# A change to a kernel

A Trainium2 kernel in Tile for eight cores. Each change is traced through the code before it is run; then its result is given, and at the end why.

## The inputs

From the reference program:

~~~python
kernel_name = 'mk_xattn_seq_d2_seqx_r2_cbe095'
~~~

The reference program's inputs, by name, type and shape, before any split over the cores:

~~~text
x: bfloat16 [4, 1024, 512]
ctx_1024: bfloat16 [4, 64, 512]
fside_Bx16xSxS2_0: bfloat16 [4, 16, 1024, 64]
L0_xattn_wq: bfloat16 [512, 1024]
L0_xattn_bq: bfloat16 [1024]
L0_xattn_wk: bfloat16 [512, 1024]
L0_xattn_bk: bfloat16 [1024]
L0_xattn_wv: bfloat16 [512, 1024]
L0_xattn_bv: bfloat16 [1024]
L0_xattn_wo: bfloat16 [1024, 512]
L0_xattn_bo: bfloat16 [512]
L0_xattn_ln_g: bfloat16 [512]
L0_xattn_ln_b: bfloat16 [512]
L1_xattn_ln1_g: bfloat16 [512]
L1_xattn_ln1_b: bfloat16 [512]
L1_xattn_ln2_g: bfloat16 [512]
L1_xattn_ln2_b: bfloat16 [512]
L1_xattn_ln3_g: bfloat16 [512]
L1_xattn_ln3_b: bfloat16 [512]
L1_xattn_a1_wq: bfloat16 [512, 512]
L1_xattn_a1_wk: bfloat16 [512, 512]
L1_xattn_a1_wv: bfloat16 [512, 512]
L1_xattn_a1_wo: bfloat16 [512, 512]
L1_xattn_a1_bo: bfloat16 [512]
L1_xattn_a2_wq: bfloat16 [512, 512]
L1_xattn_a2_wk: bfloat16 [512, 512]
L1_xattn_a2_wv: bfloat16 [512, 512]
L1_xattn_a2_wo: bfloat16 [512, 512]
L1_xattn_a2_bo: bfloat16 [512]
L1_xattn_ff_w1: bfloat16 [512, 4096]
L1_xattn_ff_b1: bfloat16 [4096]
L1_xattn_ff_w2: bfloat16 [2048, 512]
L1_xattn_ff_b2: bfloat16 [512]
L1_xattn_d_q1: bfloat16 [1]
L1_xattn_d_k1: bfloat16 [1]
L1_xattn_d_v1: bfloat16 [1]
L1_xattn_d_w1: bfloat16 [1]
L1_xattn_d_q2: bfloat16 [1]
L1_xattn_d_k2: bfloat16 [1]
L1_xattn_d_v2: bfloat16 [1]
L1_xattn_d_w2: bfloat16 [1]
~~~

## The kernel

This version passes the check below. Parts that the changes do not touch are left out, as marked.

~~~python
import ml_dtypes
import numpy as np
import concourse.bass as bass
import concourse.tile as tile
from concourse import mybir
from concourse.libnrt import (
    TRN2_NUM_CORES_PER_NODE,
    PhysicalAddress,
    get_dma_mask_from_physical,
    logical_to_physical_core_id,
)
A = mybir.ActivationFunctionType
O = mybir.AluOpType
D = mybir.dt
X = mybir.AxisListType.X
BF = D.bfloat16
F16 = D.float16
F32 = D.float32
I16 = D.int16
NODE = TRN2_NUM_CORES_PER_NODE
SCALE = 32 ** -0.5
SAFE = 80.0
QK_MAX = 32 * 128 * 128
IDENT, IDENT2, NEG, HOT, INDK, IND16 = 0, 128, 256, 384, 448, 450
NCON = 1474
def input_shard_spec():
    bt = ("core_a", "core_b")
    return {
        "x": (bt, "hbm", None),
        "ctx_1024": (bt, None, None),
        "fside_Bx16xSxS2_0": (bt, None, "hbm", None),
    }
def _phys(logical, odd):
    return logical_to_physical_core_id(logical, odd, trn_type="TRN2")
# ... lines 35 to 47 left out
def kernel(tc: tile.TileContext, ins: dict, outs: list) -> None:
    nc = tc.nc
    V, S, T, G = nc.vector, nc.scalar, nc.tensor, nc.gpsimd
    L0 = {k[9:]: v for k, v in ins.items() if k.startswith("L0_xattn_")}
    L1 = {k[9:]: v for k, v in ins.items() if k.startswith("L1_xattn_")}
    groups = [list(range(8))]
    ctab = nc.inline_tensor(_consts())
    ET = mybir.EngineType
    with (
# ... lines 57 to 59 left out
        tc.tile_pool(name="dr", bufs=4, space=bass.MemoryType.DRAM) as dr,
# ... lines 61 to 63 left out
    ):
        turn = [0]
        def mtile(shape, dt=F32, bank=None):
            if bank is None:
                bank = turn[0]
                turn[0] ^= 1
            return psM.tile(shape, dt, tag=f"m{bank}", name=f"m{bank}")
        def atile(shape, dt=F32):
            return psA.tile(shape, dt, tag="a", name="a")
        def stile(shape, dt=F32):
            return psS.tile(shape, dt, tag="s", name="s")
        l0p = tc.sbuf_pool(name="l0w", bufs=1)
        l0w = l0p.__enter__()
        def load(out, in_):
            nc.sync.dma_start(out=out, in_=in_)
        def load_w(pool, ap, kt, n, name):
            t = big[name] if name in big else pool.tile([128, kt, n], BF, name=name)
            load(t[:], ap[:, :].rearrange("(k p) n -> p k n", p=128))
            return t
        vrow0 = cst.tile([24, 128], BF, name="vrow0")
        vrow1 = cst.tile([56, 128], BF, name="vrow1")
        def load_vec(dst, r0, ap, n):
            load(dst[r0:r0 + n, :], ap[:].rearrange("(r e) -> r e", e=128))
        big = {}
        for nm, shp in (("wq0", [128, 4, 1024]), ("wk0", [128, 4, 1024]), ("bias", [128, 16, 4, 64]),
                        ("wv0", [128, 4, 1024]), ("wo0", [128, 8, 512]), ("q0", [128, 8, 512]), ("xT", [128, 4, 512])):
            big[nm] = l0w.tile(shp, BF, name=nm)
        x_sb = l0w.tile([128, 4, 512], BF, name="x_sb")
        con = cst.tile([128, NCON], BF, name="con")
        ctx_sb = l0w.tile([64, 512], BF, name="ctx_sb")
        load(con[:, 0:450], ctab[:, 0:450])
        load(x_sb[:], ins["x"][0].rearrange("(p t) d -> p t d", t=4))
        load_vec(vrow0, 0, L0["bq"], 8)
        load_vec(vrow0, 8, L0["bk"], 8)
        load_vec(vrow0, 16, L0["bv"], 8)
        load(ctx_sb[:], ins["ctx_1024"][0])
        wq0 = load_w(l0w, L0["wq"], 4, 1024, "wq0")
        wk0 = load_w(l0w, L0["wk"], 4, 1024, "wk0")
        bias = big["bias"]
        fs = ins["fside_Bx16xSxS2_0"][0].rearrange("h (p t) k -> p h t k", t=4)
        for hh in range(2):
            load(bias[:, 8 * hh:8 * hh + 8], fs[:, 8 * hh:8 * hh + 8])
        load(con[:, 450:], ctab[:, 450:])
        dlr = cst.tile([1, 8], BF, name="dlr")
        dkeys = ["d_q1", "d_k1", "d_v1", "d_w1", "d_q2", "d_k2", "d_v2", "d_w2"]
        def load_d(i):
            load(dlr[0:1, i:i + 1], L1[dkeys[i]][:].unsqueeze(0))
        rows = cst.tile([128, 512], BF, name="rows")
        ones = cst.tile([128, 128], BF, name="ones")
        V.memset(ones[:], 1.0)
        brow = [(ones[32 * i:32 * i + 1, :], rows[32 * i:32 * i + 1, :]) for i in range(4)]
        def load_row(i, ap):
            load(rows[32 * i:32 * i + 1, :], ap[:].unsqueeze(0))
        wv0 = load_w(l0w, L0["wv"], 4, 1024, "wv0")
        load_row(0, L0["bo"])
        load_d(0)
        wo0 = load_w(l0w, L0["wo"], 8, 512, "wo0")
        gb0 = l0w.tile([128, 2, 512], BF, name="gb0")
        load(gb0[:, 0, :], L0["ln_g"][:].partition_broadcast(128))
        load(gb0[:, 1, :], L0["ln_b"][:].partition_broadcast(128))
        load_d(1)
        w1k = load_w(l0w, L1["a1_wk"], 4, 512, "w1k")
        load_vec(vrow1, 0, L1["ln1_g"], 4)
        load_vec(vrow1, 4, L1["ln1_b"], 4)
        load_d(2)
        load_d(3)
        w1v = load_w(l0w, L1["a1_wv"], 4, 512, "w1v")
        load_vec(vrow1, 8, L1["ln2_g"], 4)
        load_vec(vrow1, 12, L1["ln2_b"], 4)
        load_d(4)
        load_d(5)
        w1q = load_w(l0w, L1["a1_wq"], 4, 512, "w1q")
        load_vec(vrow1, 16, L1["ln3_g"], 4)
        load_vec(vrow1, 20, L1["ln3_b"], 4)
        load_d(6)
        load_d(7)
        w2k = load_w(l0w, L1["a2_wk"], 4, 512, "w2k")
        load_vec(vrow1, 24, L1["ff_b1"], 32)
        load_row(1, L1["a1_bo"])
        load_row(2, L1["a2_bo"])
        load_row(3, L1["ff_b2"])
        w2v = load_w(l0w, L1["a2_wv"], 4, 512, "w2v")
        w2o = load_w(l0w, L1["a2_wo"], 4, 512, "w2o")
        w2q = load_w(act, L1["a2_wq"], 4, 512, "w2q")
        w1o = load_w(act, L1["a1_wo"], 4, 512, "w1o")
        ident = con[:, IDENT:IDENT + 128]
        ident2 = con[:, IDENT2:IDENT2 + 128]
        negid = con[:, NEG:NEG + 128]
        indk = con[:, INDK:INDK + 2]
        ind16 = con[0:16, IND16:IND16 + 1024]
        def rstd_of(mv, eps):
            t = wk.tile([128, 8], F32, name="lnt", bufs=6)
            v, w, a = t[:, 0:1], t[:, 1:2], t[:, 3:4]
            ti = wk.tile([128, 2], D.int32, name="lni", bufs=6)
# ... lines 158 to 168 left out
        def rstd_n(var, eps, n):
            t = wk.tile([128, 5, n], F32, name="lnt2", bufs=4)
            ti = wk.tile([128, 2, n], D.int32, name="lni2", bufs=4)
# ... lines 172 to 184 left out
        def ln_stats(src, eps):
            st = wk.tile([128, 6], F32, name="st", bufs=6)
            V.bn_stats(st[:], src)
            mv = wk.tile([128, 2], F32, name="mv", bufs=6)
            V.bn_aggr(mv[:], st[:])
            return mv[:, 0:1], rstd_of(mv, eps)
        def transpose_aff(dst, src, nt, gcol, bcol, on_act=False, mt=None):
            p = (mt or mtile)([128, 4, nt, 128], BF)
            for d in range(4):
                for i in range(nt):
                    T.transpose(p[:, d, i, :], src[:, i, 128 * d:128 * d + 128], ident)
            for d in range(4):
                o, i_ = dst[:, d, 0:128 * nt], p[:, d].rearrange("p i q -> p (i q)")
                g, b = vec1[:, gcol + d:gcol + d + 1], vec1[:, bcol + d:bcol + d + 1]
                if on_act and d % 2:
                    S.activation(o, i_, A.Identity, bias=b, scale=g)
                else:
                    V.tensor_scalar(o, i_, g, b, op0=O.mult, op1=O.add)
        def quant(dst, src, i, on_act):
            shp = list(src.shape)
            n = int(np.prod(shp[1:]))
            q = wk.tile([shp[0], n], I16, name="q16", tag="q16", bufs=3)
            qv = q[:] if len(shp) == 2 else q[:].rearrange("p (a b) -> p a b", a=shp[1])
            if on_act:
                S.activation(qv, src, A.Identity, scale=inv[0:shp[0], i:i + 1])
            else:
                V.tensor_scalar(qv, src, inv[0:shp[0], i:i + 1], None, op0=O.mult)
            V.tensor_scalar(dst, qv, 127.0, -128.0, op0=O.min, op1=O.max)
        def bias_row(p, i, **kw):
            T.matmul(p, brow[i][0], brow[i][1], **kw)
        xT = big["xT"]
        n1 = l0w.tile([128, 4, 512], BF, name="n1")
        V.memset(n1[:, 0, :], 0.0)
        p = stile([128, 512])
        for i in range(8):
            T.matmul(p[:], n1[:, 0, 0:128], n1[:, 0, :], start=True, stop=True)
        for t in range(4):
            p = mtile([128, 4, 128], BF)
# ... lines 223 to 227 left out
        vec0 = cst.tile([128, 24], F32, name="vec0")
        V.tensor_copy(vec0[:], pv[:])
        bk8 = cst.tile([128, 8], F32, name="bk8")
        V.tensor_scalar(bk8[:], vec0[:, 8:16], 0.125, None, op0=O.mult)
        ctxT = cst.tile([128, 4, 64], BF, name="ctxT")
# ... lines 233 to 236 left out
        kbd = l0w.tile([128, 8, 128], BF, name="kbd")
        vbd = l0w.tile([128, 8, 128], BF, name="vbd")
        k2bd = act.tile([128, 4, 256], BF, name="k2bd")
        v2bd = l0w.tile([128, 4, 128], BF, name="v2bd")
        Oslow = act.tile([128, 4, 512], BF, name="Oslow")
# ... lines 242 to 244 left out
        def l0_q(c):
            p = atile([128, 512])
            for k in range(4):
                T.matmul(p[:], wq0[:, k, 128 * c:128 * c + 128], xT[:, k, :], start=k == 0, stop=k == 3)
            S.activation(q0[:, c, :], p[:], A.Identity, bias=vec0[:, c:c + 1])
        def ctx_proj(w, nch, p):
            for c in range(nch):
                for k in range(4):
                    T.matmul(p[:, c, :], w[:, k, 128 * c:128 * c + 128], ctxT[:, k, :], start=k == 0, stop=k == 3)
            return p
# ... lines 255 to 263 left out
        VW0 = l0w.tile([128, 8, 512], BF, name="VW0")
        def l0_values():
            p = ctx_proj(wv0, 8, mtile([128, 8, 64], bank=0))
            for j in range(2):
                sl = slice(64 * j, 64 * j + 64)
                V.tensor_tensor(vbd[sl, :, sl], p[sl, :, :], vec0[sl, 16:24].unsqueeze(2).to_broadcast([64, 8, 64]),
                                op=O.add)
            for c in range(8):
                p = atile([128, 512])
                T.matmul(p[:], vbd[:, c, :], wo0[:, c, :], start=True, stop=True)
                S.copy(VW0[:, c, :], p[:])
        vec1 = cst.tile([128, 56], F32, name="vec1")
        dl = cst.tile([128, 8], F32, name="dl")
        inv = cst.tile([128, 9], F32, name="inv")
        der = cst.tile([128, 7], F32, name="der")
        unsafe = cst.tile([1, 2], D.int32, name="unsafe")
        hot = cst.tile([128, 64], BF, name="hot")
        def scalars():
            pv = mtile([128, 56], BF, bank=1)
            T.transpose(pv[:], vrow1[:], ident[0:56, 0:56])
            V.tensor_copy(vec1[:], pv[:])
            pd = mtile([128, 8], bank=1)
            T.matmul(pd[:], ones[0:1, :], dlr[:], start=True, stop=True)
            V.tensor_copy(dl[:], pd[:])
            V.reciprocal(inv[:, 0:8], dl[:])
            for i in range(2):
                V.scalar_tensor_tensor(der[:, 2 * i:2 * i + 1], dl[:, 4 * i:4 * i + 1], SCALE,
                                       dl[:, 4 * i + 1:4 * i + 2], op0=O.mult, op1=O.mult)
                V.tensor_tensor(der[:, 2 * i + 1:2 * i + 2], dl[:, 4 * i + 2:4 * i + 3],
                                dl[:, 4 * i + 3:4 * i + 4], op=O.mult)
            V.tensor_scalar(der[:, 4:5], der[:, 1:2], float(2 ** 24), None, op0=O.mult)
            flg = cst.tile([128, 5], F32, name="flg")
            V.tensor_scalar(flg[:, 2:3], dl[:, 3:4], 1 / 255.4, None, op0=O.is_ge)
            for i in range(2):
                V.tensor_tensor(flg[:, 0:1], der[:, 2 * i:2 * i + 1], der[:, 2 * i:2 * i + 1], op=O.mult)
                V.tensor_scalar(flg[:, 3 + i:4 + i], flg[:, 0:1], (SAFE / QK_MAX) ** 2, None, op0=O.is_le)
            V.tensor_tensor(flg[:, 3:4], flg[:, 3:4], flg[:, 2:3], op=O.mult)
            V.tensor_scalar(unsafe[:], flg[0:1, 3:5], -1.0, 1.0, op0=O.mult, op1=O.add)
            V.tensor_tensor(der[:, 6:7], der[:, 2:3], flg[:, 4:5], op=O.mult)
            V.tensor_tensor(der[:, 5:6], der[:, 0:1], flg[:, 3:4], op=O.mult)
            V.tensor_scalar(inv[:, 8:9], dl[:, 3:4], -1.0, flg[:, 3:4], op0=O.add, op1=O.mult)
            V.tensor_scalar(inv[:, 8:9], inv[:, 8:9], 1.0, None, op0=O.add)
            V.tensor_scalar(hot[:], con[:, HOT:HOT + 64], inv[:, 8:9], None, op0=O.mult)
        x1 = act.tile([128, 4, 512], BF, name="x1")
        kvo = [act.tile([128, 2, 1024], BF, name=f"kvo{i}") for i in range(2)]
        kvp = [act.tile([128, 2, 1024], BF, name=f"kvp{i}") for i in range(2)]
        Qbd = [act.tile([128, 4, 4, 256], BF, name=f"Qbd{i}") for i in range(2)]
        for z in Qbd:
            G.memset(z[:], 0.0)
        st0 = [{} for _ in range(4)]
        def l0_scores(t):
            s = stile([128, 16, 64])
            sf = s[:].rearrange("p h k -> p (h k)")
            for n in range(2):
                T.matmul(sf[:, 512 * n:512 * n + 512], ident2, bias[:, 8 * n:8 * n + 8, t, :], start=True, stop=False)
                for c in range(4 * n, 4 * n + 4):
                    T.matmul(sf[:, 128 * c:128 * c + 128], q0[:, c, 128 * t:128 * t + 128], kbd[:, c, :],
                             start=False, stop=c == 4 * n + 3)
            mx = wk.tile([128, 16], BF, name="mx")
            V.tensor_reduce(mx[:], s[:], axis=X, op=O.max)
            st0[t].update(s=s, sf=sf, mx=mx)
        def l0_softmax(t):
            s, sf, mx = st0[t]["s"], st0[t]["sf"], st0[t]["mx"]
            pm = mtile([16, 128], bank=1)
            T.matmul(pm[:], mx[:], negid, start=True, stop=True)
            nm = wk.tile([16, 128], BF, name="nm")
            S.copy(nm[:], pm[:])
            for n in range(2):
                T.matmul(sf[:, 512 * n:512 * n + 512], nm[:], ind16[:, 512 * n:512 * n + 512], start=False, stop=True,
                         skip_group_check=True)
            e = l0w.tile([128, 16, 64], BF, name="e0", bufs=2)
            S.activation(e[:], s[:], A.Exp)
            sm = wk.tile([128, 16], F32, name="sm")
            V.tensor_reduce(sm[:], e[:], axis=X, op=O.add)
            rs = wk.tile([128, 16], F32, name="rs")
            V.reciprocal(rs[:], sm[:])
            pn = l0w.tile([128, 16, 64], BF, name="pn", bufs=2)
            G.tensor_tensor(pn[:], e[:], rs[:].unsqueeze(2).to_broadcast([128, 16, 64]), op=O.mult)
            st0[t]["pn"] = pn
        def l0_out(t):
            pnf = st0[t]["pn"][:].rearrange("p h k -> p (h k)")
            pt = mtile([128, 8, 128], BF, bank=0)
            for c in range(8):
                T.transpose(pt[:, c, :], pnf[:, 128 * c:128 * c + 128], ident)
            PT = l0w.tile([128, 8, 128], BF, name="PT", bufs=2)
            S.copy(PT[:], pt[:])
            p = atile([128, 512])
            T.matmul(p[:], ident, x_sb[:, t, :], start=True, stop=False)
            bias_row(p[:], 0, start=False, stop=False)
            for c in range(8):
                T.matmul(p[:], PT[:, c, :], VW0[:, c, :], start=False, stop=c == 7)
            st0[t]["p"] = p
        def l0_norm(hf):
            ts_ = (2 * hf, 2 * hf + 1)
            mv = wk.tile([128, 2, 2], F32, name="mvn", bufs=4)
            us = []
            for i, t in enumerate(ts_):
                p = st0[t]["p"]
                st = wk.tile([128, 6], F32, name="st", bufs=6)
                V.bn_stats(st[:], p[:])
                V.bn_aggr(mv[:, :, i], st[:])
                u = l0w.tile([128, 512], F32, name="u", bufs=2)
                V.scalar_tensor_tensor(u[:], p[:], mv[:, 0, i:i + 1], gb0[:, 0, :], op0=O.subtract, op1=O.mult)
                us.append(u)
            r = rstd_n(mv[:, 1, :], 1e-6, 2)
            mv = wk.tile([128, 2, 2], F32, name="mvn", bufs=4)
            for i, t in enumerate(ts_):
                V.scalar_tensor_tensor(x1[:, t, :], us[i][:], r[:, i:i + 1], gb0[:, 1, :], op0=O.mult, op1=O.add)
                st = wk.tile([128, 6], F32, name="st", bufs=6)
                V.bn_stats(st[:], x1[:, t, :])
                V.bn_aggr(mv[:, :, i], st[:])
            r = rstd_n(mv[:, 1, :], 1e-5, 2)
            for i, t in enumerate(ts_):
                V.tensor_scalar(n1[:, t, :], x1[:, t, :], mv[:, 0, i:i + 1], r[:, i:i + 1], op0=O.subtract, op1=O.mult)
        def proj_q(w, src, dst, i, wd, on_act, mt=None):
            n = 512 // wd
            for gp in range(4 // n):
                p = (mt or mtile)([128, n, wd])
                for gi in range(n):
                    g = n * gp + gi
                    for k in range(4):
                        T.matmul(p[:, gi, :], w[:, k, 128 * g:128 * g + 128], src[:, k, 0:wd], start=k == 0, stop=k == 3)
                quant(dst(gp), p[:].rearrange("p a b -> p (a b)"), i, on_act)
        def quant_big(dst, src, i):
            for h in range(2):
                sl = slice(512 * h, 512 * h + 512)
                quant(dst[:, sl], src[:, sl], i, True)
        def qkv_half(hf):
            hT = l0w.tile([128, 4, 256], BF, name="hT", bufs=2)
            transpose_aff(hT, n1[:, 2 * hf:2 * hf + 2, :], 2, 0, 4, True, mt=lambda *a: mtile(*a, bank=1))
            kv = kvo[hf]
            p = stile([128, 4, 256])
            for g in range(4):
                for k in range(4):
                    T.matmul(p[:, g, :], w1k[:, k, 128 * g:128 * g + 128], hT[:, k, :], start=k == 0, stop=k == 3)
            quant_big(kv[:, 0, :], p[:].rearrange("p a b -> p (a b)"), 1)
            p = stile([128, 2, 512])
            for i in range(2):
                for k in range(4):
                    T.matmul(p[:, i, :], hT[:, k, 128 * i:128 * i + 128], w1v[:, k, :], start=k == 0, stop=k == 3)
            quant_big(kv[:, 1, :].bitcast(F16), p[:].rearrange("p a b -> p (a b)"), 2)
            with tc.collective(replica_groups=groups, shared_outs=[kvp[hf][:]], sems=1,
                               alternate_barrier_sems=True) as cc:
                for arm in tc.SwitchCoreId([ET.Pool], n=4 * NODE):
                    odd = arm.node_id_4 & 1
                    me, peer = _phys(arm.logical, odd), _phys(arm.logical ^ 1, odd)
                    pa = PhysicalAddress.from_phys(peer)
                    mask = get_dma_mask_from_physical(me, peer)
                    assert mask == 0xFFFF
                    cc.remote_dma(kvp[hf][:].rearrange("p a b -> p (a b)"), kv[:].rearrange("p a b -> p (a b)"),
                                  remote_sem=cc.sems[0], pid=pa.pnc, routing_id=pa.rid, dma_engine_mask=mask)
                cc.wait_inc(cc.sems[0], 16, acquire=[kvp[hf][:]])
            st0[hf]["hT"] = hT
        def q_half(hf):
            p = stile([128, 4, 256])
            for g in range(4):
                for k in range(4):
                    T.matmul(p[:, g, :], w1q[:, k, 128 * g:128 * g + 128], st0[hf]["hT"][:, k, :],
                             start=k == 0, stop=k == 3)
            for gp in range(2):
                q = wk.tile([128, 2, 256], I16, name="q16", tag="q16", bufs=3)
                S.activation(q[:], p[:, 2 * gp:2 * gp + 2, :], A.Identity, scale=inv[:, 0:1])
                for j in range(4):
                    sl = slice(32 * j, 32 * j + 32)
                    V.tensor_scalar(Qbd[hf][sl, 2 * gp:2 * gp + 2, j, :], q[sl, :, :], 127.0, -128.0, op0=O.min, op1=O.max)
        VW2 = act.tile([128, 8, 512], BF, name="VW2")
        def cross_kv():
            k2 = l0w.tile([128, 4, 64], BF, name="k2")
            quant(k2[:], ctx_proj(w2k, 4, mtile([128, 4, 64]))[:], 5, True)
            v2 = l0w.tile([128, 4, 64], BF, name="v2")
            quant(v2[:], ctx_proj(w2v, 4, mtile([128, 4, 64]))[:], 6, True)
            for rb in range(4):
                sl = slice(32 * rb, 32 * rb + 32)
                G.tensor_copy(k2bd[sl, :, 64 * rb:64 * rb + 64], k2[sl, :, :])
                G.tensor_copy(v2bd[sl, :, 64 * (rb % 2):64 * (rb % 2) + 64], v2[sl, :, :])
            for g in range(4):
                for i in range(2):
                    p = atile([128, 512])
                    sl = slice(64 * i, 64 * i + 64)
                    T.matmul(p[:], v2bd[sl, g, :], w2o[sl, g, :], start=True, stop=True)
                    V.tensor_scalar(VW2[:, 2 * g + i, :], p[:], der[:, 3:4], None, op0=O.mult)
        l0_scores(0)
        l0_scores(1)
        l0_softmax(0)
        l0_values()
        l0_softmax(1)
        l0_scores(2)
        l0_out(0)
        l0_softmax(2)
        l0_scores(3)
        l0_out(1)
        l0_softmax(3)
        l0_norm(0)
        l0_out(2)
        scalars()
        l0_out(3)
        qkv_half(0)
        l0_norm(1)
        q_half(0)
        qkv_half(1)
        q_half(1)
        cross_kv()
        l0p.__exit__(None, None, None)
        ffp = tc.sbuf_pool(name="ffw", bufs=1, reuse_waits="tile")
        ffw = ffp.__enter__()
        pieces = [(0,), (1,), (2,), (3,)]
        w1 = ffw.tile([128, 4, 4096], BF, name="w1")
        w2 = ffw.tile([128, 16, 512], BF, name="w2")
        OTs = [ffw.tile([128, 4, 128 * len(tl)], BF, name=f"OT{i}") for i, tl in enumerate(pieces)]
        w1v_ = L1["ff_w1"][:, :].rearrange("(k p) n -> p k n", p=128)
        w2v_ = L1["ff_w2"][:, :].rearrange("(k p) n -> p k n", p=128)
        ffloads = []
        for c in (2048, 2560, 3072, 3584, 0, 512, 1024, 1536):
# ... lines 477 to 479 left out
        for f in ffloads:
            load(*f)
        kvs = [kvo[0], kvo[1], kvp[0], kvp[1]]
        rv, rv2 = [nc.values_load(unsafe[:, i:i + 1], engines=[ET.PE, ET.Activation, ET.DVE], min_val=0, max_val=1,
                                  skip_runtime_bounds_check_because="1 - a product of comparison results is 0 or 1")
                   for i in range(2)]
        def self_attn_true_max():
            for t in range(4):
                hf, c0 = t // 2, 128 * (t % 2)
                for g in range(4):
                    o = atile([128, 128])
                    for j in range(4):
                        sl = slice(32 * j, 32 * j + 32)
                        s = stile([128, 1024])
                        for cp in range(4):
                            T.matmul(s[:, 256 * cp:256 * cp + 256], Qbd[hf][sl, g, j, c0:c0 + 128],
                                     kvs[cp][sl, 0, 256 * g:256 * g + 256], start=True, stop=True)
                        m = wk.tile([128, 4], F32, name="smx")
                        V.tensor_reduce(m[:, 0:1], s[:], axis=X, op=O.max)
                        V.tensor_scalar(m[:, 1:2], m[:, 0:1], der[:, 0:1], -1.0, op0=O.mult, op1=O.mult)
                        e = ffw.tile([128, 1024], BF, name="se", tag="E", bufs=6)
                        S.activation(e[:], s[:], A.Exp, scale=der[:, 0:1], bias=m[:, 1:2], accum_out=m[:, 2:3])
                        V.reciprocal(m[:, 3:4], m[:, 2:3])
                        V.tensor_tensor(m[:, 3:4], m[:, 3:4], inv[:, 3:4], op=O.mult)
                        q = ffw.tile([128, 1024], I16, name="sq", tag="E", bufs=6)
                        V.tensor_scalar(q[:], e[:], m[:, 3:4], 255.0, op0=O.mult, op1=O.min)
                        P = ffw.tile([128, 1024], BF, name="sp", tag="E", bufs=6)
                        V.tensor_scalar(P[:], q[:], 0.0, None, op0=O.max)
                        pt = mtile([128, 8, 128], BF)
                        for c in range(8):
                            T.transpose(pt[:, c, :], P[:, 128 * c:128 * c + 128], ident)
                        PT = ffw.tile([128, 8, 128], F16, name="spt", tag="E", bufs=6)
                        V.tensor_copy(PT[:], pt[:])
                        for c in range(8):
                            v0 = 512 * (c % 2) + 32 * (4 * g + j)
                            T.matmul(o[sl, :], kvs[c // 2][:, 1, v0:v0 + 32].bitcast(F16), PT[:, c, :],
                                     start=c == 0, stop=c == 7)
                    V.tensor_scalar(Oslow[:, g, 128 * t:128 * t + 128], o[:], der[:, 1:2], None, op0=O.mult)
        with tc.If(rv > 0):
            self_attn_true_max()
        class Unit:
            def __init__(u, pi, g):
                u.pi, u.g, u.t = pi, g, pieces[pi][0]
                u.fast = pi == 3 and g > 1
            def scores(u, i):
                if i == 0:
                    u.E = ffw.tile([128, 8, 4, 128], BF, name="E", tag="E", bufs=6)
                s = stile([128, 2, 4, 128])
                q0_ = 128 * (u.t % 2)
                for ci in range(2):
                    k0 = 256 * u.g + 128 * ci
                    T.matmul(s[:, ci].rearrange("p j q -> p (j q)"), kvs[i][:, 0, k0:k0 + 128],
                             Qbd[u.t // 2][:, u.g, :, q0_:q0_ + 128], start=True, stop=True)
                S.activation(u.E[:, 2 * i:2 * i + 2], s[:], A.Exp, scale=der[:, 5:6])
            def sums(u, i):
                if i == 0:
                    u.su = atile([128, 64])
                for c in (2 * i, 2 * i + 1):
                    for b in range(2):
                        for j in range(4):
                            T.matmul(u.su[32 * j:32 * j + 32, :], hot[:, 32 * b:32 * b + 32],
                                     u.E[:, c, j, 64 * b:64 * b + 64], start=c == 0 and b == 0, stop=c == 7 and b == 1)
            def recips(u):
                u.rb = wk.tile([128, 64], BF, name="rb", bufs=3)
                with nc.allow_low_precision(reason="the weights are rounded to integers next"):
                    V.reciprocal(u.rb[:], u.su[:])
                u.R = ffw.tile([128, 4, 128], BF, name="R", tag="R", bufs=4)
                if not u.fast:
                    rd = dr.tile([128, 64], BF, name="rd")
                    load(rd[:], u.rb[:])
                    load(u.R[:], rd[:].rearrange("(j d) q -> j (d q)", d=32)[:, 0:128].partition_broadcast(128))
            def spread(u):
                p = mtile([128, 4, 128])
                for b in range(2):
                    for j in range(4):
                        r = IDENT + 32 * j + b
                        T.matmul(p[:, j, 64 * b:64 * b + 64], con[:, r:r + 1].to_broadcast([128, 128]), u.rb[:],
                                 start=True, stop=True)
                S.copy(u.R[:], p[:])
            def weights(u):
                for cp in (3, 0, 1, 2):
                    e = u.E[:, 2 * cp:2 * cp + 2]
                    on_pool = cp == 3 and not u.fast
                    (G if on_pool else V).tensor_tensor(e.bitcast(I16), e, u.R[:].unsqueeze(1)
                                                        .to_broadcast([128, 2, 4, 128]), op=O.mult)
# ... lines 565 to 579 left out
        def finish(ps, xout, nout):
            nt = len(ps)
            mv = wk.tile([128, 2, nt], F32, name="mvn", bufs=4)
            for i in range(nt):
                S.copy(xout[:, i, :], ps[i][:])
                st = wk.tile([128, 6], F32, name="st", bufs=6)
                V.bn_stats(st[:], ps[i][:])
                V.bn_aggr(mv[:, :, i], st[:])
            r = rstd_n(mv[:, 1, :], 1e-5, nt)
            for i in range(nt):
                V.tensor_scalar(nout[:, i, :], xout[:, i, :], mv[:, 0, i:i + 1], r[:, i:i + 1],
                                op0=O.subtract, op1=O.mult)
        res = {}
        gat = []
        def front(pi):
# ... lines 595 to 598 left out
            x2 = act.tile([128, nt, 512], BF, name="xh", tag="xh", bufs=8)
            n2 = act.tile([128, nt, 512], BF, name="nh", tag="nh", bufs=4)
# ... lines 601 to 612 left out
            h2 = ffw.tile([128, 4, w], BF, name="h2", tag="h2", bufs=2)
            transpose_aff(h2, n2, nt, 8, 12, last, mt=mt)
            yield 3
            Q2 = ffw.tile([128, 4, w], BF, name="Q2", tag="Q2", bufs=2)
# ... lines 617 to 619 left out
            E = ffw.tile([128, 8, w], BF, name="E2", tag="U", bufs=2)
            def scores(scale, nm=None):
                for cp in range(8 // n):
                    s = mt([128, n, w])
                    for i in range(n):
                        c = n * cp + i
                        T.matmul(s[:, i, :], k2bd[:, c // 2, 128 * (c % 2):128 * (c % 2) + 128], Q2[:, c // 2, :],
                                 start=True, stop=nm is None)
                        if nm is not None:
                            T.matmul(s[:, i, :], ind16[:, 128 * c:128 * c + 128], nm, start=False, stop=True)
                    S.activation(E[:, n * cp:n * cp + n, :], s[:], A.Exp, scale=scale)
            scores(der[:, 6:7])
            with tc.If(rv2 > 0):
                mx = wk.tile([128, nt, 16], BF, name="mx2", bufs=2)
# ... lines 634 to 645 left out
                nm = wk.tile([16, w], BF, name="nm2", bufs=2)
# ... lines 647 to 653 left out
            rc = wk.tile([128, 16 * nt], F32, name="rc2", bufs=2)
            V.reciprocal(rc[:], su[:].rearrange("p a b -> p (a b)"))
            rb = wk.tile([128, 16 * nt], BF, name="rb2", bufs=2)
# ... lines 657 to 661 left out
            r16 = wk.tile([16, w], BF, name="r16", bufs=2)
# ... lines 663 to 673 left out
            x3 = act.tile([128, nt, 512], BF, name="xh", tag="xh", bufs=8)
            n3 = act.tile([128, nt, 512], BF, name="nh", tag="nh", bufs=4)
# ... lines 676 to 687 left out
            h3 = ffw.tile([128, 4, w], BF, name="h3", tag="h3", bufs=4)
# ... lines 689 to 691 left out
        def ffn(pi, U):
# ... lines 693 to 697 left out
            def ff1(c0, off):
                p = stile([128, n, w])
                for i in range(n):
                    col = off + 128 * (c0 + i)
                    for k in range(4):
                        T.matmul(p[:, i, :], w1[:, k, col:col + 128], h3[:, k, :], start=k == 0, stop=k == 3)
                return p
# ... lines 705 to 724 left out
            for i in range(nt):
# ... lines 726 to 730 left out
                y = ffw.tile([128, 512], BF, name="y", bufs=2)
# ... lines 732 to 734 left out
                cc.wait_inc(cc.sems[t], inc, acquire=[gat[t][:]])
                load(outv[:, :, t, :], gat[t][:])
                yield
        units = [Unit(pi, g) for pi in range(4) for g in range(4)]
        todo = {}
        gens = []
        def at(k, f):
            todo.setdefault(k, []).append(f)
        for n_, u in enumerate(units):
            k = 4 * n_ + 4
            for i in range(4):
                at(k - 2 + i, lambda u=u, i=i: u.sums(i))
            at(k + 1, u.recips)
            kv_ = k + 11
            if u.fast:
                at(k + 2, u.spread)
                kv_ = k + (9 if u.g == 2 else 7)
            if u.g == 3:
                at(kv_ + 3, lambda u=u: gens.append([front(u.pi), 0]))
            at(kv_ - 3, u.weights)
            at(kv_, lambda u=u: u.values(0, 4))
            at(kv_ + 1, lambda u=u: u.values(4, 8))
        def pump(k=10 ** 9):
            for e in list(gens):
                if k >= e[1]:
                    try:
                        e[1] = k + (next(e[0]) or 1)
                    except StopIteration:
                        gens.remove(e)
        def drain():
            while gens:
                for e in gens:
                    e[1] = 0
                pump()
        with tc.manual_schedule(engines={ET.SP, ET.PE}):
            for k in range(64):
                units[k // 4].scores(k % 4)
                for f in todo.get(k, []):
                    f()
                pump(k)
# ... lines 775 to 778 left out
        Us = [ffw.tile([128, 2, 16, 128], BF, name="U", tag="E", bufs=6) for _ in range(2)]
        gat += [ffw.tile([128, 8, 512], BF, name="ga", tag="E", bufs=6) for _ in range(4)]
        with tc.collective(replica_groups=groups, shared_outs=[g[:] for g in gat], sems=4) as cc:
            for pi in range(4):
                gens.append([ffn(pi, Us[pi // 2][:, pi % 2]), 0])
                drain()
        ffp.__exit__(None, None, None)
~~~

## The check

Each version is built for the chip and then run in the instruction-level simulator with its race detector on. The run must end, and the outputs must be finite and agree with the reference within bounds. A version can fail by a data race, a semaphore race, a deadlock, NaN or inf, wrong values, a read of memory that it has not written, or a refusal by the build. The simulator fills memory that was never written with NaN and refuses most reads of bytes that still belong to an earlier tile. Tile gives a tile its slot at its first write; tiles of one tag take their slots in the order in which the code first writes them, while other ready work may be reordered; a deadlock over slots is found when the kernel is built. The race detector takes semaphore waits and drains, with what follows from them, as order. Queue order serves between TensorE's matmuls and transposes, except in the row-tile case below; on another engine it does not order a compute instruction's write after an earlier compute instruction's read, whatever the distance. It also counts as data races, when nothing orders them, two engines on one PSUM bank and 32-partition quadrant, reads included; two matmuls from different row tiles of one tiling mode into one bank and quadrant; and two Pool instructions in which different Q7 cores both read or both write the same 16 partitions, the cores being counted from each operand's start partition. A wait on an engine's compute instruction covers its earlier compute instructions. Most reads of SBUF or PSUM bytes last written under another tensor's name are refused, padding included.

## Change 1, to the kernel above

~~~diff
--- before.py
+++ after.py
@@ -98,16 +98,19 @@
         load_vec(vrow0, 16, L0["bv"], 8)
         load(ctx_sb[:], ins["ctx_1024"][0])
         wq0 = load_w(l0w, L0["wq"], 4, 1024, "wq0")
+        dlr = cst.tile([1, 8], BF, name="dlr")
+        dkeys = ["d_q1", "d_k1", "d_v1", "d_w1", "d_q2", "d_k2", "d_v2", "d_w2"]
+        def load_d(i):
+            load(dlr[0:1, i:i + 1], L1[dkeys[i]][:].unsqueeze(0))
         wk0 = load_w(l0w, L0["wk"], 4, 1024, "wk0")
+        load_d(0)
         bias = big["bias"]
         fs = ins["fside_Bx16xSxS2_0"][0].rearrange("h (p t) k -> p h t k", t=4)
         for hh in range(2):
             load(bias[:, 8 * hh:8 * hh + 8], fs[:, 8 * hh:8 * hh + 8])
+            load_d(1 + hh)
         load(con[:, 450:], ctab[:, 450:])
-        dlr = cst.tile([1, 8], BF, name="dlr")
-        dkeys = ["d_q1", "d_k1", "d_v1", "d_w1", "d_q2", "d_k2", "d_v2", "d_w2"]
-        def load_d(i):
-            load(dlr[0:1, i:i + 1], L1[dkeys[i]][:].unsqueeze(0))
+        load_d(3)
         rows = cst.tile([128, 512], BF, name="rows")
         ones = cst.tile([128, 128], BF, name="ones")
         V.memset(ones[:], 1.0)
@@ -116,27 +119,23 @@
             load(rows[32 * i:32 * i + 1, :], ap[:].unsqueeze(0))
         wv0 = load_w(l0w, L0["wv"], 4, 1024, "wv0")
         load_row(0, L0["bo"])
-        load_d(0)
+        load_d(4)
         wo0 = load_w(l0w, L0["wo"], 8, 512, "wo0")
+        load_d(5)
         gb0 = l0w.tile([128, 2, 512], BF, name="gb0")
         load(gb0[:, 0, :], L0["ln_g"][:].partition_broadcast(128))
         load(gb0[:, 1, :], L0["ln_b"][:].partition_broadcast(128))
-        load_d(1)
+        load_d(6)
+        load_d(7)
         w1k = load_w(l0w, L1["a1_wk"], 4, 512, "w1k")
         load_vec(vrow1, 0, L1["ln1_g"], 4)
         load_vec(vrow1, 4, L1["ln1_b"], 4)
-        load_d(2)
-        load_d(3)
         w1v = load_w(l0w, L1["a1_wv"], 4, 512, "w1v")
         load_vec(vrow1, 8, L1["ln2_g"], 4)
         load_vec(vrow1, 12, L1["ln2_b"], 4)
-        load_d(4)
-        load_d(5)
         w1q = load_w(l0w, L1["a1_wq"], 4, 512, "w1q")
         load_vec(vrow1, 16, L1["ln3_g"], 4)
         load_vec(vrow1, 20, L1["ln3_b"], 4)
-        load_d(6)
-        load_d(7)
         w2k = load_w(l0w, L1["a2_wk"], 4, 512, "w2k")
         load_vec(vrow1, 24, L1["ff_b1"], 32)
         load_row(1, L1["a1_bo"])
@@ -200,10 +199,10 @@
                     S.activation(o, i_, A.Identity, bias=b, scale=g)
                 else:
                     V.tensor_scalar(o, i_, g, b, op0=O.mult, op1=O.add)
-        def quant(dst, src, i, on_act):
+        def quant(dst, src, i, on_act, tag="q16"):
             shp = list(src.shape)
             n = int(np.prod(shp[1:]))
-            q = wk.tile([shp[0], n], I16, name="q16", tag="q16", bufs=3)
+            q = wk.tile([shp[0], n], I16, name="q16", tag=tag, bufs=3)
             qv = q[:] if len(shp) == 2 else q[:].rearrange("p (a b) -> p a b", a=shp[1])
             if on_act:
                 S.activation(qv, src, A.Identity, scale=inv[0:shp[0], i:i + 1])
@@ -278,32 +277,33 @@
         der = cst.tile([128, 7], F32, name="der")
         unsafe = cst.tile([1, 2], D.int32, name="unsafe")
         hot = cst.tile([128, 64], BF, name="hot")
-        def scalars():
+        def vectors():
             pv = mtile([128, 56], BF, bank=1)
             T.transpose(pv[:], vrow1[:], ident[0:56, 0:56])
             V.tensor_copy(vec1[:], pv[:])
+        def scalars():
             pd = mtile([128, 8], bank=1)
             T.matmul(pd[:], ones[0:1, :], dlr[:], start=True, stop=True)
             V.tensor_copy(dl[:], pd[:])
             V.reciprocal(inv[:, 0:8], dl[:])
             for i in range(2):
-                V.scalar_tensor_tensor(der[:, 2 * i:2 * i + 1], dl[:, 4 * i:4 * i + 1], SCALE,
-                                       dl[:, 4 * i + 1:4 * i + 2], op0=O.mult, op1=O.mult)
-                V.tensor_tensor(der[:, 2 * i + 1:2 * i + 2], dl[:, 4 * i + 2:4 * i + 3],
+                G.tensor_tensor(der[:, 2 * i:2 * i + 1], dl[:, 4 * i:4 * i + 1], dl[:, 4 * i + 1:4 * i + 2], op=O.mult)
+                G.tensor_scalar(der[:, 2 * i:2 * i + 1], der[:, 2 * i:2 * i + 1], SCALE, None, op0=O.mult)
+                G.tensor_tensor(der[:, 2 * i + 1:2 * i + 2], dl[:, 4 * i + 2:4 * i + 3],
                                 dl[:, 4 * i + 3:4 * i + 4], op=O.mult)
-            V.tensor_scalar(der[:, 4:5], der[:, 1:2], float(2 ** 24), None, op0=O.mult)
+            G.tensor_scalar(der[:, 4:5], der[:, 1:2], float(2 ** 24), None, op0=O.mult)
             flg = cst.tile([128, 5], F32, name="flg")
-            V.tensor_scalar(flg[:, 2:3], dl[:, 3:4], 1 / 255.4, None, op0=O.is_ge)
+            G.tensor_scalar(flg[:, 2:3], dl[:, 3:4], 1 / 255.4, None, op0=O.is_ge)
             for i in range(2):
-                V.tensor_tensor(flg[:, 0:1], der[:, 2 * i:2 * i + 1], der[:, 2 * i:2 * i + 1], op=O.mult)
-                V.tensor_scalar(flg[:, 3 + i:4 + i], flg[:, 0:1], (SAFE / QK_MAX) ** 2, None, op0=O.is_le)
-            V.tensor_tensor(flg[:, 3:4], flg[:, 3:4], flg[:, 2:3], op=O.mult)
+                G.tensor_tensor(flg[:, 0:1], der[:, 2 * i:2 * i + 1], der[:, 2 * i:2 * i + 1], op=O.mult)
+                G.tensor_scalar(flg[:, 3 + i:4 + i], flg[:, 0:1], (SAFE / QK_MAX) ** 2, None, op0=O.is_le)
+            G.tensor_tensor(flg[:, 3:4], flg[:, 3:4], flg[:, 2:3], op=O.mult)
             V.tensor_scalar(unsafe[:], flg[0:1, 3:5], -1.0, 1.0, op0=O.mult, op1=O.add)
-            V.tensor_tensor(der[:, 6:7], der[:, 2:3], flg[:, 4:5], op=O.mult)
-            V.tensor_tensor(der[:, 5:6], der[:, 0:1], flg[:, 3:4], op=O.mult)
-            V.tensor_scalar(inv[:, 8:9], dl[:, 3:4], -1.0, flg[:, 3:4], op0=O.add, op1=O.mult)
-            V.tensor_scalar(inv[:, 8:9], inv[:, 8:9], 1.0, None, op0=O.add)
-            V.tensor_scalar(hot[:], con[:, HOT:HOT + 64], inv[:, 8:9], None, op0=O.mult)
+            G.tensor_tensor(der[:, 6:7], der[:, 2:3], flg[:, 4:5], op=O.mult)
+            G.tensor_tensor(der[:, 5:6], der[:, 0:1], flg[:, 3:4], op=O.mult)
+            G.tensor_scalar(inv[:, 8:9], dl[:, 3:4], -1.0, flg[:, 3:4], op0=O.add, op1=O.mult)
+            G.tensor_scalar(inv[:, 8:9], inv[:, 8:9], 1.0, None, op0=O.add)
+            G.tensor_scalar(hot[:], con[:, HOT:HOT + 64], inv[:, 8:9], None, op0=O.mult)
         x1 = act.tile([128, 4, 512], BF, name="x1")
         kvo = [act.tile([128, 2, 1024], BF, name=f"kvo{i}") for i in range(2)]
         kvp = [act.tile([128, 2, 1024], BF, name=f"kvp{i}") for i in range(2)]
@@ -331,8 +331,11 @@
             for n in range(2):
                 T.matmul(sf[:, 512 * n:512 * n + 512], nm[:], ind16[:, 512 * n:512 * n + 512], start=False, stop=True,
                          skip_group_check=True)
-            e = l0w.tile([128, 16, 64], BF, name="e0", bufs=2)
+            e = l0w.tile([128, 16, 64], BF, name="e0", bufs=3)
             S.activation(e[:], s[:], A.Exp)
+            st0[t]["e"] = e
+        def l0_sum(t):
+            e = st0[t]["e"]
             sm = wk.tile([128, 16], F32, name="sm")
             V.tensor_reduce(sm[:], e[:], axis=X, op=O.add)
             rs = wk.tile([128, 16], F32, name="rs")
@@ -384,24 +387,22 @@
                     for k in range(4):
                         T.matmul(p[:, gi, :], w[:, k, 128 * g:128 * g + 128], src[:, k, 0:wd], start=k == 0, stop=k == 3)
                 quant(dst(gp), p[:].rearrange("p a b -> p (a b)"), i, on_act)
-        def quant_big(dst, src, i):
-            for h in range(2):
-                sl = slice(512 * h, 512 * h + 512)
-                quant(dst[:, sl], src[:, sl], i, True)
         def qkv_half(hf):
             hT = l0w.tile([128, 4, 256], BF, name="hT", bufs=2)
             transpose_aff(hT, n1[:, 2 * hf:2 * hf + 2, :], 2, 0, 4, True, mt=lambda *a: mtile(*a, bank=1))
             kv = kvo[hf]
-            p = stile([128, 4, 256])
-            for g in range(4):
+            for gp in range(2):
+                p = mtile([128, 2, 256], bank=gp)
+                for gi in range(2):
+                    g = 2 * gp + gi
+                    for k in range(4):
+                        T.matmul(p[:, gi, :], w1k[:, k, 128 * g:128 * g + 128], hT[:, k, :], start=k == 0, stop=k == 3)
+                quant(kv[:, 0, 512 * gp:512 * gp + 512], p[:].rearrange("p a b -> p (a b)"), 1, True)
+            for i in range(2):
+                p = atile([128, 512])
                 for k in range(4):
-                    T.matmul(p[:, g, :], w1k[:, k, 128 * g:128 * g + 128], hT[:, k, :], start=k == 0, stop=k == 3)
-            quant_big(kv[:, 0, :], p[:].rearrange("p a b -> p (a b)"), 1)
-            p = stile([128, 2, 512])
-            for i in range(2):
-                for k in range(4):
-                    T.matmul(p[:, i, :], hT[:, k, 128 * i:128 * i + 128], w1v[:, k, :], start=k == 0, stop=k == 3)
-            quant_big(kv[:, 1, :].bitcast(F16), p[:].rearrange("p a b -> p (a b)"), 2)
+                    T.matmul(p[:], hT[:, k, 128 * i:128 * i + 128], w1v[:, k, :], start=k == 0, stop=k == 3)
+                quant(kv[:, 1, 512 * i:512 * i + 512].bitcast(F16), p[:], 2, True)
             with tc.collective(replica_groups=groups, shared_outs=[kvp[hf][:]], sems=1,
                                alternate_barrier_sems=True) as cc:
                 for arm in tc.SwitchCoreId([ET.Pool], n=4 * NODE):
@@ -415,58 +416,65 @@
                 cc.wait_inc(cc.sems[0], 16, acquire=[kvp[hf][:]])
             st0[hf]["hT"] = hT
         def q_half(hf):
-            p = stile([128, 4, 256])
-            for g in range(4):
-                for k in range(4):
-                    T.matmul(p[:, g, :], w1q[:, k, 128 * g:128 * g + 128], st0[hf]["hT"][:, k, :],
-                             start=k == 0, stop=k == 3)
             for gp in range(2):
+                p = mtile([128, 2, 256], bank=gp)
+                for gi in range(2):
+                    g = 2 * gp + gi
+                    for k in range(4):
+                        T.matmul(p[:, gi, :], w1q[:, k, 128 * g:128 * g + 128], st0[hf]["hT"][:, k, :],
+                                 start=k == 0, stop=k == 3)
                 q = wk.tile([128, 2, 256], I16, name="q16", tag="q16", bufs=3)
-                S.activation(q[:], p[:, 2 * gp:2 * gp + 2, :], A.Identity, scale=inv[:, 0:1])
+                S.activation(q[:], p[:], A.Identity, scale=inv[:, 0:1])
                 for j in range(4):
                     sl = slice(32 * j, 32 * j + 32)
                     V.tensor_scalar(Qbd[hf][sl, 2 * gp:2 * gp + 2, j, :], q[sl, :, :], 127.0, -128.0, op0=O.min, op1=O.max)
         VW2 = act.tile([128, 8, 512], BF, name="VW2")
         def cross_kv():
             k2 = l0w.tile([128, 4, 64], BF, name="k2")
-            quant(k2[:], ctx_proj(w2k, 4, mtile([128, 4, 64]))[:], 5, True)
+            quant(k2[:], ctx_proj(w2k, 4, mtile([128, 4, 64]))[:], 5, True, tag="q16s")
             v2 = l0w.tile([128, 4, 64], BF, name="v2")
-            quant(v2[:], ctx_proj(w2v, 4, mtile([128, 4, 64]))[:], 6, True)
+            quant(v2[:], ctx_proj(w2v, 4, mtile([128, 4, 64]))[:], 6, True, tag="q16s")
             for rb in range(4):
                 sl = slice(32 * rb, 32 * rb + 32)
                 G.tensor_copy(k2bd[sl, :, 64 * rb:64 * rb + 64], k2[sl, :, :])
                 G.tensor_copy(v2bd[sl, :, 64 * (rb % 2):64 * (rb % 2) + 64], v2[sl, :, :])
             for g in range(4):
+                p = stile([128, 2, 512])
                 for i in range(2):
-                    p = atile([128, 512])
                     sl = slice(64 * i, 64 * i + 64)
-                    T.matmul(p[:], v2bd[sl, g, :], w2o[sl, g, :], start=True, stop=True)
-                    V.tensor_scalar(VW2[:, 2 * g + i, :], p[:], der[:, 3:4], None, op0=O.mult)
+                    T.matmul(p[:, i, :], v2bd[sl, g, :], w2o[sl, g, :], start=True, stop=True)
+                S.activation(VW2[:, 2 * g:2 * g + 2, :], p[:], A.Copy, scale=der[:, 3:4])
         l0_scores(0)
         l0_scores(1)
         l0_softmax(0)
+        l0_softmax(1)
+        l0_sum(0)
+        l0_scores(2)
+        l0_softmax(2)
         l0_values()
-        l0_softmax(1)
-        l0_scores(2)
+        l0_sum(1)
+        l0_scores(3)
+        l0_softmax(3)
         l0_out(0)
-        l0_softmax(2)
-        l0_scores(3)
+        l0_sum(2)
         l0_out(1)
-        l0_softmax(3)
+        l0_sum(3)
         l0_norm(0)
         l0_out(2)
         scalars()
+        vectors()
         l0_out(3)
+        cross_kv()
         qkv_half(0)
         l0_norm(1)
         q_half(0)
         qkv_half(1)
         q_half(1)
-        cross_kv()
         l0p.__exit__(None, None, None)
         ffp = tc.sbuf_pool(name="ffw", bufs=1, reuse_waits="tile")
         ffw = ffp.__enter__()
         pieces = [(0,), (1,), (2,), (3,)]
+        E0 = ffw.tile([128, 8, 4, 128], BF, name="E", tag="E", bufs=6)
         w1 = ffw.tile([128, 4, 4096], BF, name="w1")
         w2 = ffw.tile([128, 16, 512], BF, name="w2")
         OTs = [ffw.tile([128, 4, 128 * len(tl)], BF, name=f"OT{i}") for i, tl in enumerate(pieces)]
@@ -497,33 +505,34 @@
                         m = wk.tile([128, 4], F32, name="smx")
                         V.tensor_reduce(m[:, 0:1], s[:], axis=X, op=O.max)
                         V.tensor_scalar(m[:, 1:2], m[:, 0:1], der[:, 0:1], -1.0, op0=O.mult, op1=O.mult)
-                        e = ffw.tile([128, 1024], BF, name="se", tag="E", bufs=6)
+                        e = ffw.tile([128, 1024], BF, name="se", tag="U", bufs=2)
                         S.activation(e[:], s[:], A.Exp, scale=der[:, 0:1], bias=m[:, 1:2], accum_out=m[:, 2:3])
                         V.reciprocal(m[:, 3:4], m[:, 2:3])
                         V.tensor_tensor(m[:, 3:4], m[:, 3:4], inv[:, 3:4], op=O.mult)
-                        q = ffw.tile([128, 1024], I16, name="sq", tag="E", bufs=6)
-                        V.tensor_scalar(q[:], e[:], m[:, 3:4], 255.0, op0=O.mult, op1=O.min)
-                        P = ffw.tile([128, 1024], BF, name="sp", tag="E", bufs=6)
-                        V.tensor_scalar(P[:], q[:], 0.0, None, op0=O.max)
+                        q = e[:].bitcast(I16)
+                        V.tensor_scalar(q, e[:], m[:, 3:4], 255.0, op0=O.mult, op1=O.min)
+                        P = e
+                        V.tensor_scalar(P[:], q, 0.0, None, op0=O.max)
                         pt = mtile([128, 8, 128], BF)
                         for c in range(8):
                             T.transpose(pt[:, c, :], P[:, 128 * c:128 * c + 128], ident)
-                        PT = ffw.tile([128, 8, 128], F16, name="spt", tag="E", bufs=6)
+                        PT = ffw.tile([128, 8, 128], F16, name="spt", tag="U", bufs=2)
                         V.tensor_copy(PT[:], pt[:])
                         for c in range(8):
                             v0 = 512 * (c % 2) + 32 * (4 * g + j)
                             T.matmul(o[sl, :], kvs[c // 2][:, 1, v0:v0 + 32].bitcast(F16), PT[:, c, :],
                                      start=c == 0, stop=c == 7)
                     V.tensor_scalar(Oslow[:, g, 128 * t:128 * t + 128], o[:], der[:, 1:2], None, op0=O.mult)
-        with tc.If(rv > 0):
-            self_attn_true_max()
+        def guard():
+            with tc.If(rv > 0):
+                self_attn_true_max()
         class Unit:
             def __init__(u, pi, g):
                 u.pi, u.g, u.t = pi, g, pieces[pi][0]
                 u.fast = pi == 3 and g > 1
             def scores(u, i):
                 if i == 0:
-                    u.E = ffw.tile([128, 8, 4, 128], BF, name="E", tag="E", bufs=6)
+                    u.E = E0 if u is units[0] else ffw.tile([128, 8, 4, 128], BF, name="E", tag="E", bufs=6)
                 s = stile([128, 2, 4, 128])
                 q0_ = 128 * (u.t % 2)
                 for ci in range(2):
@@ -740,12 +749,21 @@
         gens = []
         def at(k, f):
             todo.setdefault(k, []).append(f)
+        order = [(units[g], i) for i in (0, 2, 1, 3) for g in range(4)]
+        order += [(u, i) for u in units[4:] for i in range(4)]
+        at(12, guard)
         for n_, u in enumerate(units):
             k = 4 * n_ + 4
-            for i in range(4):
-                at(k - 2 + i, lambda u=u, i=i: u.sums(i))
+            if u.pi == 0:
+                k = 13 + u.g
+                for i in range(4):
+                    at(k + 1, lambda u=u, i=i: u.sums(i))
+                kv_ = 23 + 2 * u.g
+            else:
+                for i in range(4):
+                    at(k - 2 + i, lambda u=u, i=i: u.sums(i))
+                kv_ = k + 11
             at(k + 1, u.recips)
-            kv_ = k + 11
             if u.fast:
                 at(k + 2, u.spread)
                 kv_ = k + (9 if u.g == 2 else 7)
@@ -768,7 +786,8 @@
                 pump()
         with tc.manual_schedule(engines={ET.SP, ET.PE}):
             for k in range(64):
-                units[k // 4].scores(k % 4)
+                u, i = order[k]
+                u.scores(i)
                 for f in todo.get(k, []):
                     f()
                 pump(k)
~~~

### Trace

**Step 1. Inventory of the hunks.**
- `dlr`, `dkeys`, `load_d` move up. The eight one-element loads sit in other places of the SP order.
- `quant` gains a `tag`. `cross_kv` uses the new tag `q16s`.
- `scalars` splits into `vectors` (vec1) and `scalars`. Most [128,1] arithmetic on `der`, `flg`, `inv`, `hot` moves from V to G.
- `l0_softmax` loses its sum, which becomes `l0_sum`. `e0` has 3 buffers.
- `qkv_half` puts K in `m0`/`m1` and V in tag `a`. `q_half` uses `m0`/`m1`.
- `cross_kv` uses `s` tiles and an ACT Copy, and moves before `qkv_half(0)`.
- `E0` is created first in `ffw`. The slow path uses tag `U` in place, and becomes `guard`, called at k=12.
- The first four units are interleaved by `order`, with new times for sums, recips, weights, values and front.

**Step 2. Are all eight dlr elements written before the matmul?** Indices: 0 after wk0, 1 and 2 from `load_d(1 + hh)`, 3 after con, 4 after row 0, 5 after wo0, then 6 and 7. That is 0..7, once each, into the same tile. `scalars` comes later in the code. Closed.

**Step 3. Pool arithmetic.** `dl`, `der`, `flg`, `inv`, `con`, `hot` are all `cst` SBUF tiles. `pd` in PSUM is still read by `V.tensor_copy`, so no Pool operand is in PSUM. Every Pool operand starts at partition 0 with 128 partitions, so each Q7 core sees its own 16 partitions. `der[:, 0:1] = dl0*dl1`, then times SCALE, is the old product up to rounding. `flg[:, 0:1]` is reused for i=0 and 1, which is a tile access that the dependency tracking orders. `unsafe` on V reads `flg[0:1, 3:5]` after Pool's write, a tracked cross-engine edge. `der` columns: 0,1,2,3 in the loop, then 4,6,5, so all seven are written. `inv[:, 8:9]` is written before `hot` reads it. No fault.

**Step 4. L0 order.** The tag `s` tile is 16*64*4 = 4096 B, two banks. Scores(0), scores(1) take two tiles. Scores(2) follows exp(0), and scores(3) follows exp(1). `e0`: t=0,1,2 take three slots, and t=3 needs slot 0, whose readers in `l0_sum(0)` are already issued. `pn` with 2 buffers: sum(2) comes after out(0), and sum(3) after out(1). `st0[t]["e"]` is set by softmax(t) before sum(t) in all four cases. Closed.

**Step 5. cross_kv earlier.** It needs `inv` and `der[:, 3:4]` from `scalars`, which precedes it. It does not use `vec1`. PSUM: `p` is [128,2,512] fp32. i=0 goes to one bank from rows 0-63, and i=1 to the other bank from rows 64-127. Do different row tiles meet in a bank? Within a slot bank i only ever gets row tile i, and a reused slot waits for ACT's read. The ACT output `VW2[:, 2g:2g+2, :]` has the same shape, 2x512, with a per-partition scale, which ACTIVATE takes as a pointer operand. Values match the old V product. `q16s` is 256*2 B by three buffers, used twice.

**Step 6. qkv_half and tag `a`.** K: `mtile([128, 2, 256])` is 2048 B, one bank. Group gi=0 ends (k=3) before gi=1's start clears bits, so its data stays. Destination columns 512*gp match g=2gp, 2gp+1. V: columns 512*i match as well.
Question: out(2) and out(3) hold `p` in tag `a` until `l0_norm(1)`, yet `qkv_half(0)` writes two `a` tiles before `l0_norm(1)` in the code. The buffer count of `psA` is not shown. Two is what fits beside four `s` and two `m` banks. So the first V matmul needs a release by norm(1)'s reads. Does norm(1) need anything from qkv_half(0)? It reads `p`, `gb0` and `mv`, and writes `x1` and `n1[:, 2:4]`, while qkv_half(0) reads `n1[:, 0:2]`. `u` has 2 buffers freed by norm(0). `mvn` (4) and `st` (6) cycle only through norms. This code is outside `manual_schedule`, so ready VectorE work may pass the blocked matmul, and no cycle exists in the data. The one doubt is the Pool-only `SwitchCoreId` between them. It is a discrete unit that depends on `kv`, and nothing printed makes V work wait for it. Probably fine, a real residual risk.

**Step 7. q_half.** `p[:]` and `q[:]` are both [128,2,256], and the target `Qbd` slice is 2gp:2gp+2 as before.

**Step 8. Space.** l0w, in bytes: six 8192 tiles 49152; xT, x_sb, n1 12288; ctx_sb 1024; gb0 2048; six weights 24576; kbd, vbd, v2bd 5120; VW0 8192; e0 6144; pn, PT, u, hT 16384; k2, v2 1024: 125952. act comes to about 71680 and cst to about 5950, together 203582. The limit is about 208 KiB (224-16 KiB), so about 9200 remains for `wk`. `wk` shows q16 3072, q16s 1536 and small tiles of about 4000. It appears to fit, but the default buffer counts and left-out tiles prevent a final total. Growth is 3584 B.

**Step 9. guard.** It moves to k=12, first in its todo list. Live then: E of four units, and no `a` tile (sums start at 14). Tag `U` with 2 buffers: `e` takes one and `PT` the other; the next `e` waits for transposes already issued. `q` and `P` rewrite `e` at the same element positions and width, so in-place is element-exact even in a two-port mode. There are 64 `mtile` calls, so `turn` keeps its parity. `Oslow` is written at 12, before the first values at 23. Kvs were acquired earlier.

**Step 10. Interleaved units.** k=0..3 i=0, 4..7 i=2, 8..11 i=1, 12..15 i=3. `E` is created at i=0 for each but `units[0]`, which takes `E0`. Sums for u0..u3 at 14,15,16,17 follow their last scores at 12,13,14,15. Recips share the key and are appended after the sums. `R` (4 buffers): u4's recips at 21 reuse u0's, whose weights are at 20. `rb` (3): u3 waits only on u0's load, already in SP order.

**Step 11. E slots.** Six buffers: u0..u3, u4 at 16, u5 at 20. u6 at k=24 needs u0's slot, whose `values(4, 8)` is in todo[24], after the k=24 scores. Is this a deadlock on manual PE? The scores matmuls write only `s`, and the first write of `E` is ACT's Exp, which can wait. PE next runs u0's values, which frees E, then k=25 uses the other `s` slot. k=26 needs exp(24), now free to run. u7 at 28 follows u1's 26; u8 at 32 follows u2's 28. Closed.

**Step 12. `a` tiles in the loop.** u5's su is open 22-25; u0 values 23-24, u1 25-26, u2 27-28, u3 29-30. u6's su is 26-29, and at 26 u1's values come first in the list. At most two are open even if values uses `a`. Front(0) starts at 32 instead of 30, and front(1) stays at 46. The bodies of front and values are partly left out.

**Step 13. Weighing.** No printed line gives a certain fault. The riskiest new access is qkv_half(0)'s `a` tile ahead of norm(1). It is closed by norm(1) having no input from qkv_half(0) and by free scheduling there. Next come SBUF room and front(0)'s new phase. The forecast is a pass, with deadlock as the leading alternative.

Verdict before the run: it passes the check (chance of passing: 70 in 100).

### Result

The version passed the check.

## Why change 1 passed

A near version deadlocked:

~~~text
concourse.bass_interp.DeadlockException: Deadlock detected!
Tile se_2097 (needed by I-2087, BassTileConditionalBlock from kernel.py::527) is waiting for a slot of tag 'E' of pool 'ffw' (bufs=6); only 4 of that tag's slots are held (by E_1997, E_2032, E_2037, E_2042), but this control-flow block can't start until as many are free as its body uses.
If the tiles on a line above must be live at the same time, raise bufs= for their tag or give some of them another tag.
Core 0, ins I-4233, InstMatmult from kernel.py::540 deadlocked waiting for instruction I-2087, BassTileConditionalBlock from kernel.py::527 to start in instruction I-4233
[cut]
~~~

From that version to this one (the hunks that bear on the fault; 4 others are left out):

~~~diff
--- before.py
+++ after.py
@@ -506,5 +506,5 @@
                         V.tensor_reduce(m[:, 0:1], s[:], axis=X, op=O.max)
                         V.tensor_scalar(m[:, 1:2], m[:, 0:1], der[:, 0:1], -1.0, op0=O.mult, op1=O.mult)
-                        e = ffw.tile([128, 1024], BF, name="se", tag="E", bufs=6)
+                        e = ffw.tile([128, 1024], BF, name="se", tag="U", bufs=2)
                         S.activation(e[:], s[:], A.Exp, scale=der[:, 0:1], bias=m[:, 1:2], accum_out=m[:, 2:3])
                         V.reciprocal(m[:, 3:4], m[:, 2:3])
@@ -517,5 +517,5 @@
                         for c in range(8):
                             T.transpose(pt[:, c, :], P[:, 128 * c:128 * c + 128], ident)
-                        PT = ffw.tile([128, 8, 128], F16, name="spt", tag="E", bufs=6)
+                        PT = ffw.tile([128, 8, 128], F16, name="spt", tag="U", bufs=2)
                         V.tensor_copy(PT[:], pt[:])
                         for c in range(8):
~~~

The place most likely to break is the slow path's entry into the manually scheduled loop. At `at(12, guard)` units 0 to 3 have each written their `E` tile at k=0..3, and none is released until its values (unit 0's last part runs at 24).

The near version drew `se` and `spt` from tag `E`. Its message gives the deciding rule: the control-flow block "can't start until as many are free as its body uses". Four of six slots were held, so two were free, and they did not suffice. The exact demand is not printed. A TensorE matmul waited for the block; likely the four holders needed later work behind it.

The passing version draws both from `tag="U", bufs=2`. The only other printed tile of that tag is `E2` in `front`, whose first run is queued at 32. Both slots are therefore free at entry, whatever tag `E` holds. Within the body, `q = e[:].bitcast(I16)` and `P = e` leave only two tiles of that tag per trip.

Key 12 precedes the first `sums` at 14, so no `su` holds an `a` tile when the block starts. The 4 hunks left out are not printed, and the two lines shown are not run without them. They are, however, the lines that take the block's demand off tag `E`, which the message names.

On a chip. No chip run of this version is shown, and a pass in the simulator leaves that open.

The trace in hindsight. The forecast was right. Step 9 decided it, but only partly: it noted "E of four units" and the two `U` buffers. It did not state that a block needs its slots free before it starts, nor that `E2` takes `U` no earlier than 32. Step 11 closed the `E` rotation correctly.

The pass settles the open doubts of step 6 (`a` tiles ahead of `l0_norm(1)`, where the two `psA` buffers were inferred from left-out lines) and of step 8 (space, with `wk` incomplete). It also settles step 12, which rested on the left-out bodies of `front` and `values`. The deadlock named as leading alternative was at another place than the near version's.

To carry over. When a Tile conditional block is moved among live tiles, count the slots of each tag its body draws on that are free at the block's start, not just those its trips rotate through.
